# A change to a kernel

A Trainium2 kernel in raw Bass. Each change is traced through the code before it is run; then its result is given, and at the end why.

## The inputs

The reference program's inputs, by name, type and shape:

~~~text
x: float32 [64, 32, 256]
ctx_1024: float32 [64, 257, 256]
mask_Bx1xS2_ik1: int32 [64, 1, 257]
L0_xattn_Wq: float32 [256, 256]
L0_xattn_bq: float32 [256]
L0_xattn_Wk: float32 [256, 256]
L0_xattn_bk: float32 [256]
L0_xattn_Wv: float32 [256, 256]
L0_xattn_bv: float32 [256]
L0_xattn_Wo: float32 [256, 256]
L0_xattn_bo: float32 [256]
L0_xattn_g0: float32 [256]
L0_xattn_beta0: float32 [256]
L0_attn_W_q: float32 [256, 256]
L0_attn_W_k: float32 [256, 256]
L0_attn_W_v: float32 [256, 256]
L0_attn_W_b: float32 [256, 4]
L0_attn_conv_w_q: float32 [256, 4]
L0_attn_conv_w_k: float32 [256, 4]
L0_attn_conv_w_v: float32 [256, 4]
L0_attn_fir_short_w: float32 [4, 64, 3]
L0_attn_fir_long_w: float32 [4, 64, 31]
L0_attn_W_fuse1: float32 [1024, 512]
L0_attn_b_fuse1: float32 [512]
L0_attn_W_fuse2: float32 [512, 16]
L0_attn_b_fuse2: float32 [16]
L0_attn_others_log_tau: float32 [4]
L0_attn_norm_w: float32 [64]
L0_attn_W_o: float32 [256, 256]
L0_ffn_W1: float32 [8, 1024, 256]
L0_ffn_W2: float32 [8, 256, 1024]
L0_ffn_Wr: float32 [8, 256]
L1_xattn_Wq: float32 [256, 256]
L1_xattn_bq: float32 [256]
L1_xattn_Wk: float32 [256, 256]
L1_xattn_bk: float32 [256]
L1_xattn_Wv: float32 [256, 256]
L1_xattn_bv: float32 [256]
L1_xattn_Wo: float32 [256, 256]
L1_xattn_bo: float32 [256]
L1_attn_Wq: float32 [1024, 256]
L1_attn_Wk: float32 [256, 256]
L1_attn_Wv: float32 [256, 256]
L1_attn_Wo: float32 [256, 1024]
L1_attn_q_norm_w: float32 [64]
L1_attn_k_norm_w: float32 [64]
L1_ffn_gate_w: float32 [16, 256]
L1_ffn_bias_e: float32 [16]
L1_ffn_up_w: float32 [16, 128, 256]
L1_ffn_down_w: float32 [16, 256, 128]
L1_ffn_shared_up: float32 [512, 256]
L1_ffn_shared_down: float32 [256, 512]
~~~

## The kernel

This version passes the check below. Parts that the changes do not touch are left out, as marked.

~~~python
from contextlib import ExitStack
import numpy as np
import concourse.bass as bass
from concourse import mybir
F32 = mybir.dt.float32
F32R = mybir.dt.float32r
I32 = mybir.dt.int32
ALU = mybir.AluOpType
ACT = mybir.ActivationFunctionType
AX = mybir.AxisListType
P = 128
B, L, D = 64, 32, 256
DC = D // P
NK = 257
ROWS = B * L
NT = ROWS // P
NP = NT // 2
BT = P // L
NG = ROWS // 512
E0, FC0 = 8, 8
BLOCK = 256
TOP_BLOCKS = ROWS // BLOCK
BLOCKS = (2 * ROWS + E0 * (BLOCK - 1)) // BLOCK
CHUNKS = BLOCKS * BLOCK // P
KV = 2 * NK + 2 * D
AHEAD = (2, 29, 9, 12, 12)
class Sig:
    def __init__(self, sem, held):
        self.sem, self.held, self.raised = sem, held, 0
    def up(self, by=1):
        self.raised += by
        return self.sem, by
    def at(self, n):
        return self.sem, self.held + n
class Layer:
    def __init__(self, K, tag, side="left"):
        self.K, self.tag, self.side, self.ctx, self.sigs = K, tag, side, ExitStack(), []
    def __enter__(self):
# ... lines 39 to 44 stand in the diff
        self.ctx.close()
    def sb(self, name, shape, dt=F32):
        return self.ctx.enter_context(self.K.nc.sbuf_tensor(f"{self.tag}_{name}", shape, dt, side=self.side))
    def sig(self, who, name):
        spare = self.K.spare.get(who)
        sem, held = spare.pop(0) if spare else (self.K.new_sem(f"{who}_{self.tag}_{len(self.sigs)}_{name}"), 0)
        s = Sig(sem, held)
        self.sigs.append((who, s))
        return s
    def sigs_of(self, who, names):
        return [self.sig(who, n) for n in names.split()]
class Room(Layer):
    def __init__(self, Y, tag):
        super().__init__(Y.K, tag, Y.side)
        self.Y = Y
    def sig(self, who, name):
        return self.Y.sig(who, name)
class Kern:
    def __init__(self, nc, ctx, ins, out):
        self.nc, self.ctx, self.ins, self.out, self.spare = nc, ctx, ins, out, {}
    def new_sem(self, name):
        return self.ctx.enter_context(self.nc.semaphore(name))
    def sb(self, name, shape, dt=F32):
        return self.ctx.enter_context(self.nc.sbuf_tensor(name, shape, dt))
def product3(e, out, w, x, start, stop):
    (wh, wl), (xh, xl) = w, x
    e.matmul(out, wh, xh, start=start, stop=False)
    e.matmul(out, wh, xl, start=False, stop=False)
    return e.matmul(out, wl, xh, start=False, stop=stop)
def features(w):
    return w.rearrange("(c p) m -> p c m", p=P)
def cols(t, width=P):
    return slice(t * width, (t + 1) * width)
def copy(e, out, src):
    if e.engine == mybir.EngineType.Activation:
        return e.activation(out, src, ACT.Copy)
    return e.tensor_copy(out, src)
def add_bias(e, out, src, bias):
# ... lines 83 to 87 left out
        self.K = Y.K
# ... lines 89 to 91 left out
        K = self.K
# ... lines 93 to 95 left out
        K = self.K
# ... lines 97 to 107 left out
    def act(self, e):
        K = self.K
        e.wait_ge(*self.var.at(1))
        e.activation(K.std[:, :], K.std[:, :], ACT.Sqrt).then_inc(*self.root.up())
class NormTranspose:
    RING = 8
    def __init__(self, Y, xnT=None, logits=None, rows=None):
        self.K, self.xnT, self.logits, self.rows = Y.K, xnT, logits, rows
# ... lines 116 to 128 left out
        K = self.K
# ... lines 130 to 140 left out
        K = self.K
# ... lines 142 to 166 left out
    def act(self, e, beside=None):
        K = self.K
        for t in range(NT):
            e.wait_ge(*self.tr.at(t + 1))
            if self.logits and self.passing and t >= self.RING:
                e.wait_ge(*self.mm.at((t - self.RING) // 4 + 1))
            e.activation(self.passed(t) if self.passing else self.xnT[:, :, cols(t)],
                         K.ps[:, t % 2, 0:D].rearrange("p (c n) -> p c n", c=DC), ACT.Copy).then_inc(*self.ev.up())
            if beside:
                beside(t)
        if self.logits:
            e.wait_ge(*self.mm.at(NG))
            e.activation(self.raw[:, :], K.ps[:, 2, :], ACT.Copy).then_inc(*self.out.up())
class KvPlace:
    def __init__(self, Y, at, name):
        self.at, self.st, self.used = at, Y.sig("dma", name), 0
    def free(self, e):
        if self.used:
            e.wait_ge(*self.st.at(16 * self.used))
    def store(self, e, out):
        e.dma_start(out, self.at).then_inc(*self.st.up(16))
        self.used += 1
class KeysAhead:
    SLOTS = 3
    def __init__(self, Y):
        self.K, self.Y = Y.K, Y
        self.w, self.bk = Y.sb("w", [P, 2, DC, D]), Y.sb("bk", [P, DC])
        self.ctx = places(Y.sb("ctx", [P, self.SLOTS, DC, NK]))
# ... lines 195 to 197 left out
        self.own = [KvPlace(Y, at, f"kv{n}") for n, at in enumerate(places(Y.sb("kv", [P, 2, KV])))]
# ... lines 199 to 205 left out
    def load(self, e, b):
        s = b % self.SLOTS
        e.dma_start(self.ctx[s], self.K.ins["ctxT"][b, :, :].rearrange("(c p) k -> p c k", p=P)).then_inc(*self.ld_c[s].up(16))
    def begin(self, e):
# ... lines 210 to 212 left out
        for b in range(self.SLOTS):
            self.load(e, b)
    def pe(self, e, n):
        for j in range(self.formed, min(self.formed + n, self.last)):
# ... lines 217 to 219 left out
            ctx, out = self.ctx[s], self.K.ps[:, banks[(j - first) % many], :]
# ... lines 221 to 226 left out
            if part < 2:
                for c in range(DC):
                    done = e.matmul(out[:, 0:NK], self.w[:, 0, c, cols(part)], ctx[:, c, :], start=(c == 0), stop=(c == DC - 1))
            else:
                for t in range(2):
                    for c in range(DC):
                        done = e.matmul(out[:, cols(t, D)], ctx[:, c, cols(t)], self.w[:, 1, c, :],
# ... lines 234 to 236 left out
    def wait_taken(self, e):
        e.wait_ge(*self.ev.at(self.formed))
    def act(self, e, n):
        for j in range(self.taken, min(self.taken + n, self.last)):
            b, part = divmod(j, 3)
            first, banks, kv = self.host_of(j)
            place = kv[(b - first // 3) % len(kv)]
            src = self.K.ps[:, banks[(j - first) % len(banks)], :]
            e.wait_ge(*self.mm.at(j + 1))
            if part == 0:
                place.free(e)
            if part < 2:
                done = e.activation(place.at[:, cols(part, NK)], src[:, 0:NK], ACT.Identity, bias=self.bk[:, part:part + 1])
            else:
                done = e.activation(place.at[:, 2 * NK:KV], src, ACT.Copy)
            done.then_inc(*self.ev.up())
            self.taken = j + 1
            if part == 2:
                if b + self.SLOTS < B:
                    self.load(e, b + self.SLOTS)
                e.wait_ge(*self.ev.at(j + 1))
                place.store(e, self.K.kv[b])
def places(t):
    return [t[:, s] for s in range(t.shape[1])]
class FeatureGemm:
    def __init__(self, Y, name, w, inT, finish):
        self.K, self.w, self.inT, self.finish = Y.K, w, inT, finish
        self.mm = Y.sig("pe", name)
        self.ev = [Y.sig(who, f"{name}{m}") for m, (who, _) in enumerate(finish)]
    def pe(self, e):
        for g in range(NG):
            for m in range(DC):
                if g >= 2:
                    e.wait_ge(*self.ev[m].at(g - 1))
                for k in range(DC):
                    done = e.matmul(self.K.ps[:, 2 * (g % 2) + m, :], self.w[:, k, cols(m)], self.inT[:, k, cols(g, 512)],
                                    start=(k == 0), stop=(k == DC - 1))
                done.then_inc(*self.mm.up())
    def take(self, e, who):
        for g in range(NG):
            for m, (own, emit) in enumerate(self.finish):
                if own == who:
                    e.wait_ge(*self.mm.at(2 * g + m + 1))
                    emit(e, g, self.K.ps[:, 2 * (g % 2) + m, :]).then_inc(*self.ev[m].up())
    def wait_taken(self, e):
        for s in self.ev:
            e.wait_ge(*s.at(NG))
class OutputRows:
    def __init__(self, Y, name, inT, w, kc):
        self.K, self.inT, self.w, self.kc = Y.K, inT, w, kc
        self.mm, self.ev = Y.sig("pe", name), Y.sig("dve", name)
    def pe(self, e):
        for t in range(NT):
            if t >= 4:
                e.wait_ge(*self.ev.at(t - 3))
            for k in range(self.kc):
                done = e.matmul(self.K.ps[:, t % 4, 0:D], self.inT[:, k, cols(t)], self.w[:, k, :],
                                start=(k == 0), stop=(k == self.kc - 1))
            done.then_inc(*self.mm.up())
# ... lines 296 to 304 left out
        K.x_loaded, K.masks_loaded = [q.at(16) for q in loaded], shapes.at(32)
# ... lines 306 to 313 left out
        K.load_rest = rest
        with K.nc.Block() as block:
            @block.sync
            def _(e):
                rows(e, 0)
            @block.gpsimd
            def _(e):
                e.memset(K.ident[:, :], 0.0).then_inc(*zero.up())
                e.wait_ge(*zero.at(1))
                e.affine_select(out=K.ident[:, :], in_=K.ident[:, :], compare_op=ALU.not_equal, fill=1.0, base=0,
                                pattern=[[-1, P]], channel_multiplier=1)
def cross_attention_0(K):
    I = K.ins
    KS, GT = 4, 4
    K.front = DeltaWeights(K)
    A = K.keys
    A.host(AHEAD[0], (6, 7), A.own)
    with Layer(K, "a0") as Y:
        sb = Y.sb
# ... lines 333 to 350 left out
        l_key, l_val = ([Y.sig("dma", f"{n}{s}") for s in range(KS)] for n in ("keys", "values"))
# ... lines 352 to 364 left out
        with K.nc.Block() as block:
            @block.sync
            def _(e):
                def keys(t):
# ... lines 369 to 380 left out
                def values(t):
# ... lines 382 to 384 left out
                    for c in range(2):
                        e.dma_start(ctxR[:, s, c, :, :], I["ctx"][at, cols(c), :].rearrange(
                            "b p d -> p b d")).then_inc(*l_val[s].up(16))
                    e.dma_start(ctxL[:, s, :, :], I["ctx"][at, NK - 1:NK, :].rearrange(
# ... lines 389 to 393 left out
                keys(0)
# ... lines 395 to 401 left out
                for t in range(1, NT):
                    keys(t)
                    masks(t)
                    values(t)
                K.front.load(e)
                K.keys.begin(e)
            @block.gpsimd
            def _(e):
                e.wait_ge(*ld_vo.at(80))
                for t in range(NT):
                    s = t % 2
                    e.wait_ge(*l_msk[s].at(64 * (t // 2 + 1)))
                    if t >= 2:
                        e.wait_ge(*v_sm.at(t - 1))
                    e.tensor_scalar(off[:, s, :], mask[:, s, :], 0.0, -1e9, ALU.is_equal, ALU.mult).then_inc(*p_off.up())
                    e.wait_ge(*p_off.at(t + 1))
                    e.tensor_scalar(keep[:, s, :], off[:, s, :], 0.0, None, ALU.is_equal).then_inc(*p_keep.up())
                    e.wait_ge(*v_xn.at(t + 1))
                    e.tensor_tensor(K.x[:, t, :], K.x[:, t, :], beta0[:, :], ALU.add).then_inc(*p_beta.up())
            @block.tensor
            def _(e):
# ... lines 423 to 467 left out
                def scores(t):
# ... lines 469 to 476 left out
                    for c in range(DC):
                        for b in range(BT):
                            own = slice(at.start + L * b, at.start + L * b + L)
                            done = e.matmul(K.ps[L * b:L * b + L, s, 0:NK], kqT[:, g, c, own], ctxT[:, k, c, b, :],
# ... lines 481 to 491 left out
                def weigh(t):
# ... lines 493 to 499 left out
                    for c in range(2):
                        for b, own in enumerate(lanes):
                            e.matmul(K.ps[own, 3, 0:D], prT[:, s, c, own], ctxR[:, k, c, b, :], start=(c == 0), stop=False)
                    for b, own in enumerate(lanes):
                        done = e.matmul(K.ps[own, 3, 0:D], prL[:, s, own], ctxL[:, k, b, :], start=False, stop=True)
# ... lines 505 to 542 left out
                A.pe(e, 3 * AHEAD[0])
# ... lines 544 to 668 left out
            def _(e):
# ... lines 670 to 715 left out
                A.act(e, 3 * AHEAD[0] - 2)
# ... lines 717 to 724 left out
    src, at, rows = n % 2, (SHORT, SHORT + LONG)[n // 2], cols(half, ROWS // 2)
    return e.activation(F[:, 2 + n, rows], F[:, src, rows], ACT.Copy, scale=fir[:, src, at - 1:at])
def later_tap(e, F, fir, half, n, sh):
    src, at, rows = n % 2, (SHORT, SHORT + LONG)[n // 2], cols(half, ROWS // 2)
# ... lines 729 to 731 left out
class DeltaWeights:
    def __init__(self, K):
        self.K = K
        self.Y = Y = Layer(K, "b0w", "right")
# ... lines 736 to 738 left out
    def load(self, e):
        I = self.K.ins
        for j, n in enumerate("qkv"):
            e.dma_start(self.wqkv[:, j, :, :], features(I["L0_attn_W_" + n])).then_inc(*self.loaded.up(16))
        e.dma_start(self.conv[:, :, :, :], I["L0_attn_conv"]).then_inc(*self.loaded.up(16))
def delta_attention(K):
    I = K.ins
    wqkv, conv, ld_1 = K.front.wqkv, K.front.conv, K.front.loaded
    with Layer(K, "b0") as Y:
        sb = Y.sb
# ... lines 749 to 766 left out
        A = K.keys
        A.host(AHEAD[1], (6, 7), A.own)
# ... lines 769 to 781 left out
                def _(e):
                    e.dma_start(wb[:, :, :], features(I["L0_attn_W_b32"])).then_inc(*ld_b.up(16))
                    e.dma_start(fir[:, :, :], I["L0_attn_fir"]).then_inc(*ld_f.up(16))
                    e.dma_start(bf1[:, :], I["L0_attn_b_fuse1"]).then_inc(*ld_2.up(16))
                    e.dma_start(f2[:, :, :], features(I["L0_attn_W_fuse2"])).then_inc(*ld_2.up(16))
                    e.dma_start(bf2[:, :], I["L0_attn_b_fuse2"].partition_broadcast(P)).then_inc(*ld_2.up(16))
                    e.dma_start(ltau[:, :], I["L0_attn_others_log_tau"].partition_broadcast(P)).then_inc(*ld_2.up(16))
                    e.dma_start(nw[:, :], I["L0_attn_norm_w"]).then_inc(*ld_2.up(16))
                    e.dma_start(wo[:, :, :], features(I["L0_attn_W_o"])).then_inc(*ld_2.up(16))
# ... lines 791 to 860 left out
                def _(e):
                    for g in range(NG):
                        for c in range(4):
                            e.wait_ge(*a_silu.at(6 * g + c + 3))
                            if g >= 2:
                                e.wait_ge(*t_n.at(g - 1))
                            x = qk[:, c, cols(g, 512)]
                            e.tensor_tensor(sq[:, g % 2, c, :], x, x, ALU.mult).then_inc(*p_sq.up())
# ... lines 869 to 968 left out
        K.front.Y.close()
# ... lines 970 to 975 left out
        sb = Y.sb
        AS = sb("AS", [P, NT, 2, H0, L])
        A, M = (sb(n, [P, 2, L, L]) for n in "AM")
# ... lines 979 to 1208 left out
            def _(e):
                ahead.pe(e, 4)
            @block.scalar
            def _(e):
                e.activation(tau[:, :], ltau[:, :], ACT.Exp).then_inc(*a_tau.up())
                e.activation(raw[:, :, :], lg[:, :, :, 3], ACT.Sigmoid).then_inc(*a_sig.up())
                e.wait_ge(*v_sub.at(1))
                e.activation(oth[:, :, :, :], oth[:, :, :, :], ACT.Exp).then_inc(*a_exp.up())
                ahead.act(e, 4)
# ... lines 1218 to 1288 left out
            def _(e):
                for t in range(NT):
                    if t >= 2:
                        e.wait_ge(*v_a0.at(t - 1))
                    e.tensor_tensor(by_head(pm[:, t % 2, 3, :]), by_head(dr[:, t, :]), gate(t, 2), ALU.mult).then_inc(*p_p3.up())
            @block.scalar
            def _(e):
                for t in range(NT):
                    e.wait_ge(*v_a1.at(t + 1))
                    if t >= 2:
                        e.wait_ge(*v_ss.at(t - 1))
                    e.activation(sq[:, t % 2, :], dr[:, t, :], ACT.Square).then_inc(*a_sq.up())
                    ahead.act(e, 2 if t % 2 or t == 0 else 1)
                e.wait_ge(*v_eps.at(1))
                e.activation(ss[:, :, :], ss[:, :, :], ACT.Sqrt).then_inc(*a_root.up())
                for t in range(NT):
                    s = t % 2
                    e.wait_ge(*t_oT.at(t + 1))
                    if t >= 2:
                        e.wait_ge(*t_o.at(t - 1))
                    e.activation(xs[:, s, :, :], K.ps[:, 4 + s, 0:D].rearrange("p (c n) -> p c n", c=DC),
                                 ACT.Copy, scale=nw[:, 0:1]).then_inc(*a_oT.up())
                K.norms["f0"].act(e)
# ... lines 1312 to 1348 left out
        _, T, n = p.shape
# ... lines 1350 to 1383 left out
def experts_0(K):
    I = K.ins
    E, FC, H = E0, FC0, BLOCK // P
    WIDE, RING, TAIL = FC0 * D, 4, 6
    with Layer(K, "f0") as Y:
        sb = Y.sb
        kv1 = KvPlace(Y, sb("kv1", [P, KV])[:, :], "kv1")
# ... lines 1391 to 1398 left out
        with Room(Y, "f0r") as Z:
# ... lines 1400 to 1403 left out
            own = Z.sb("own", [P, 2, NT, E])
# ... lines 1405 to 1416 left out
            A = K.keys
            A.host(AHEAD[2], (6, 7), A.own + [kv1])
# ... lines 1419 to 1424 left out
            (v_max, v_sub, v_sum, v_inv, v_p, v_ch, v_count, v_over, v_blocks, v_under, v_base, v_last, v_at, v_own, v_slot,
             v_passed, v_row, v_own2, v_gate, v_tot, v_inv2) = Z.sigs_of(
                "dve", "max sub sum inv p ch count over blocks under base last at own slot passed row own2 gate tot inv2")
# ... lines 1428 to 1444 left out
        A = K.keys
        kv2, kv3 = (KvPlace(Y, at, f"kv{n + 2}") for n, at in enumerate(
            places(place1[:, 0:2 * KV].rearrange("p (s n) -> p s n", s=2))))
        A.host(AHEAD[3], (0, 1, 2, 3), A.own + [kv2, kv3, kv1])
        assert AHEAD[3] % 5 == 2
# ... lines 1450 to 1452 left out
        with K.nc.Block() as block:
# ... lines 1454 to 1511 left out
            def _(e):
                e.dma_start(wr[:, :, :], features(I["L0_ffn_Wr32"])).then_inc(*ld_r.up(16))
                for t in range(NT):
                    e.wait_ge(*T.xn.at(t + 1))
                    e.dma_start(K.rows[cols(t), :], xr[:, t, :]).then_inc(*st_r.up(16))
                for j in range(BLOCKS):
                    e.wait_ge(*a_y.at(j + 1))
                    e.dma_start(K.outs[j * BLOCK:(j + 1) * BLOCK, :].rearrange("(n p) d -> p n d", p=P),
                                yo[:, j % 2, :, :]).then_inc(*st_y[j % 2].up(16))
            @block.tensor
            def _(e):
# ... lines 1523 to 1574 left out
                A.pe(e, 3 * AHEAD[2] - 22)
# ... lines 1576 to 1584 left out
                A.pe(e, 3 * AHEAD[3])
            @block.scalar
            def _(e):
# ... lines 1588 to 1601 left out
                A.act(e, 3 * AHEAD[2] - 10)
# ... lines 1603 to 1626 left out
                A.act(e, 3 * AHEAD[3] - TAIL)
                K.norms["a1"].act(e)
                A.act(e, TAIL)
                for place in (kv1, kv2, kv3):
                    place.free(e)
            @block.vector
            def _(e):
# ... lines 1634 to 1678 left out
                for k in range(2):
                    e.scalar_tensor_tensor(own[:, k, :, :], rank[:, :, :], float(k), at[:, :, :],
# ... lines 1681 to 1685 left out
                e.tensor_reduce(slot_f[:, :], own[:, :, :, :].rearrange("p k t e -> p (k t) e"), AX.X, ALU.add).then_inc(*v_slot.up())
# ... lines 1687 to 1709 left out
                    e.tensor_tensor(at_lane[:, n:n + 8, :], K.lanes.unsqueeze(1).to_broadcast([P, 8, P]),
                                    lane[:, n:n + 8].unsqueeze(2).to_broadcast([P, 8, P]), ALU.is_equal).then_inc(*v_at_lane.up())
                for k in range(2):
                    e.scalar_tensor_tensor(own[:, k, :, :], rank[:, :, :], float(k), rl[:, :, :],
                                           ALU.is_equal, ALU.mult).then_inc(*v_own2.up())
                e.wait_ge(*t_named.at(1))
                e.tensor_scalar(token[:, :], K.ps[:, 1, 0:CHUNKS], float(ROWS // 2), None, ALU.add).then_inc(*v_token.up())
                e.wait_ge(*v_own2.at(2))
                e.tensor_reduce(gate[:, :], own[:, :, :, :].rearrange("p k t e -> p (k t) e"), AX.X, ALU.add).then_inc(*v_gate.up())
                e.wait_ge(*v_gate.at(1))
                e.tensor_tensor(tot[:, :], gate[:, 0:NT], gate[:, NT:2 * NT], ALU.add).then_inc(*v_tot.up())
                e.wait_ge(*v_tot.at(1))
                e.reciprocal(tot[:, :], tot[:, :]).then_inc(*v_inv2.up())
                e.wait_ge(*v_inv2.at(1))
                e.tensor_tensor(gates[:, :, :], gate[:, :].rearrange("p (k t) -> p k t", k=2),
                                tot[:, :].unsqueeze(1).to_broadcast([P, 2, NT]), ALU.mult).then_inc(*v_gates.up())
                low1(0)
                e.wait_ge(*v_gates.at(1))
                turned(0)
                for j in range(BLOCKS):
                    if j and j + 1 < BLOCKS:
                        turned(j + 1)
                    for q in range(4):
                        e.wait_ge(*a_h.at(4 * j + q + 1))
                        e.tensor_tensor(h[1][:, j % 2, 2 * q:2 * q + 2, :], hr[:, q, :, :], h[0][:, j % 2, 2 * q:2 * q + 2, :].bitcast(F32),
                                        ALU.subtract).then_inc(*v_l.up())
                    if j + 1 < BLOCKS:
                        low1(j + 1)
                    if j == 0:
                        turned(1)
                    low2(j)
                for t in range(NT):
                    e.wait_ge(*ld_g[t % RING].at(32 * (t // RING + 1)))
                    for k in range(2):
                        if k:
                            e.wait_ge(*v_x.at(2 * t + 1))
                        e.scalar_tensor_tensor(K.x[:, t, :], yg[:, t % RING, k, :], gates[:, k, t:t + 1], K.x[:, t, :],
                                               ALU.mult, ALU.add).then_inc(*v_x.up())
# ... lines 1748 to 1754 stand in the diff
        wq, wv, wo = (sb(n, [P, DC, D]) for n in ("wq", "wv", "wo"))
        bq, bv = (sb(n, [P, DC]) for n in ("bq", "bv"))
        bo = sb("bo", [P, D])
        qb = sb("qb", [P, DC, B, 2, L])
        kv = sb("kv", [P, RV, KV])
        vL = sb("vL", [HG, 2, LB, D])
        pr = sb("pr", [P, 3, HG, NK])
# ... lines 1762 to 1767 stand in the diff
        oT = xnT
        def load(e, b):
            e.dma_start(kv[:, b % RV, :], K.kv[b]).then_inc(*ld_kv[b % RV].up(16))
        with Layer(K, "a1q") as Z:
# ... lines 1772 to 1778 stand in the diff
            def queries(e, g, ps, m):
                for p in range(2):
                    done = e.tensor_scalar(qb[:, m, 16 * g:16 * g + 16, p, :], ps.rearrange("p (b l) -> p b l", l=L),
                                           bq[:, m:m + 1], K.quarter[:, p:p + 1], ALU.add, ALU.mult)
                return done
            Q = FeatureGemm(Z, "q", wq, xnT, [("dve", lambda e, g, ps, m=m: queries(e, g, ps, m)) for m in range(DC)])
            p_zero = Z.sig("pool", "zero")
            v_vl = Z.sig("dve", "vl")
            t_vl = Z.sig("pe", "vl")
            with K.nc.Block() as block:
                @block.sync
                def _(e):
                    for w, n in ((wv, "Wv"), (wq, "Wq"), (wo, "Wo")):
                        e.dma_start(w[:, :, :], features(I[f"L1_xattn_{n}T"])).then_inc(*ld.up(16))
                    e.dma_start(cl[:, :, :], features(I["ctxLT"])).then_inc(*ld.up(16))
                    for w, n in ((bq, "bq"), (bv, "bv")):
                        e.dma_start(w[:, :], I["L1_xattn_" + n]).then_inc(*ld.up(16))
                    e.dma_start(bo[:, :], I["L1_xattn_bo"].partition_broadcast(P)).then_inc(*ld.up(16))
                    for b in range(RV):
                        load(e, b)
                    e.wait_ge(*v_vl.at(HG))
                    e.dma_start(K.vlast, vlm[:, :, :]).then_inc(*d_vl.up(16))
                    e.wait_ge(*d_vl.at(16))
                    for j in range(2):
                        e.dma_start(vL[:, j, :, :], K.vlast[cols(j, LB)].rearrange("b r d -> r b d")).then_inc(*ld_v[j].up(16))
                @block.tensor
                def _(e):
                    A.pe(e, 2)
                    T.pe(e, lambda t: A.pe(e, 1))
                    e.wait_ge(*ld.at(112))
                    for c in range(DC):
                        done = e.matmul(K.ps[0:B, 4, 0:D], cl[:, c, :], wv[:, c, :], start=(c == 0), stop=(c == DC - 1))
                    done.then_inc(*t_vl.up())
                    for c in range(DC):
                        done = e.matmul(K.ps[:, 5, 0:D], bv[:, c:c + 1].to_broadcast([P, P]), wo[:, c, :],
# ... lines 1814 to 1828 stand in the diff
                @block.vector
                def _(e):
                    T.dve(e)
                    e.wait_ge(*p_zero.at(1))
                    e.wait_ge(*t_vl.at(1))
                    for r in range(HG):
                        own = cols(r, L)
                        e.tensor_copy(vlm[:, r, :].rearrange("b (c f) -> b c f", c=DC)[:, :, own],
                                      K.ps[0:B, 4, 0:D].rearrange("b (c f) -> b c f", c=DC)[:, :, own]).then_inc(*v_vl.up())
# ... lines 1838 to 1844 stand in the diff
        v_T, v_mx, v_half, v_oT, v_inv, v_x = Y.sigs_of("dve", "T mx half oT inv x")
        p_pr, p_bo = Y.sigs_of("pool", "pr bo")
        def has(b):
            return 0 <= b < B
        def bank(b, r):
            return (HG * b + r) % SB
        def kT(b, c):
            return kv[:, b % RV, cols(c, NK)]
# ... lines 1853 to 1869 stand in the diff
                    e.tensor_tensor(K.x[:, t, :], K.x[:, t, :], bo[:, :], ALU.add).then_inc(*p_bo.up())
                for b in range(B):
                    e.wait_ge(*v_inv.at(b + 1))
                    e.tensor_tensor(pr[:, b % 3, :, :], pr[:, b % 3, :, :],
                                    inv[:, b % 2, :].unsqueeze(2).to_broadcast([P, HG, NK]), ALU.mult).then_inc(*p_pr.up())
                    t = b // BT + 2
                    if b % BT == 0 and t < NT:
                        e.tensor_tensor(K.x[:, t, :], K.x[:, t, :], bo[:, :], ALU.add).then_inc(*p_bo.up())
                    if b >= 2 * LB and b % BT:
                        K.next.piece(e, (b - 2 * LB) // BT * (BT - 1) + b % BT - 1)
            @block.tensor
            def _(e):
                def turn_last(b):
                    e.wait_ge(*p_pr.at(b + 1))
                    if b:
                        e.wait_ge(*a_TL.at(b))
                        e.wait_ge(*v_oT.at(b))
                    e.transpose(K.ps[0:HG, 7, P:2 * P], pr[:, b % 3, :, NK - 1], K.ident[:, :]).then_inc(*t_TL.up())
                def scores(b):
                    e.wait_ge(*ld_kv[b % RV].at(16 * (b // RV + 1)))
                    if b:
                        e.wait_ge(*a_e.at(HG * b - HG + 2))
                    for c in range(DC):
                        for r in range(HG):
                            own = slice(L * r, L * r + L)
                            done = e.matmul(K.ps[64 * c:64 * c + 64, bank(b, r), 0:NK],
                                            qb[own, c, b, :, :].rearrange("p h q -> p (h q)"), kT(b, c)[own, :], start=True, stop=True)
                    done.then_inc(*t_S.up())
                def turn_probs(b, t):
                    e.wait_ge(*p_pr.at(b + 1))
                    if t:
                        e.wait_ge(*a_T.at(b + 1))
                    elif b:
                        e.wait_ge(*v_T.at(b))
                    for r in range(HG):
                        done = e.transpose(K.ps[:, 6, cols(r)], pr[:, b % 3, r, cols(t)], K.ident[:, :])
                    done.then_inc(*t_T.up())
                def weigh(b):
                    s = b // LB % 2
                    e.wait_ge(*a_T.at(b + 1))
                    e.wait_ge(*v_T.at(b + 1))
                    e.wait_ge(*a_TL.at(b + 1))
                    e.wait_ge(*ld_v[s].at(16 * (b // LB // 2 + 1)))
                    for c in range(DC):
                        for t in range(3):
                            for r in range(HG):
                                out, own = K.ps[L * r:L * r + L, 7, cols(c, 64)], slice(P * c + L * r, P * c + L * r + L)
                                if t < 2:
                                    done = e.matmul(out, v(b, t)[:, own], prT[:, b % 2, t, r, cols(c, 64)], start=(t == 0), stop=False)
                                else:
                                    done = e.matmul(out, vL[:, s, b % LB, own], prL[:, b % 2, cols(c, 64)], start=False, stop=True)
                    done.then_inc(*t_P.up())
                def outputs(t):
                    e.wait_ge(*v_oT.at(BT * t + BT))
                    e.wait_ge(*a_e.at(HG * B))
                    if t >= 4:
                        e.wait_ge(*v_x.at(t - 3))
                    for c in range(DC):
                        done = e.matmul(K.ps[:, t % 4, 0:D], oT[:, c, cols(t)], wo[:, c, :], start=(c == 0), stop=(c == DC - 1))
                    done.then_inc(*t_O.up())
# ... lines 1930 to 1935 stand in the diff
                        turn_probs(i - 2, 0)
                    if has(i - 3):
                        weigh(i - 3)
                    if i == B:
                        for t in range(4):
                            outputs(t)
                    if has(i - 2):
                        turn_probs(i - 2, 1)
                for t in range(4, NT):
                    outputs(t)
            @block.scalar
            def _(e):
                def exponents(b):
                    e.wait_ge(*v_mx.at(b + 1))
                    if b >= 2:
                        e.wait_ge(*v_inv.at(b - 1))
                    if b >= 3:
                        e.wait_ge(*t_TL.at(b - 2))
                        e.wait_ge(*t_T.at(2 * b - 4))
                    for r in range(HG):
                        e.activation(pr[:, b % 3, r, :], K.ps[:, bank(b, r), 0:NK], ACT.Exp, bias=neg[:, b % 2, r:r + 1],
                                     accum_out=tot[:, b % 2, r:r + 1]).then_inc(*a_e.up())
                def turned(b):
                    e.wait_ge(*t_T.at(2 * b + 1))
                    if b >= 2:
                        e.wait_ge(*t_P.at(b - 1))
                    e.activation(prT[:, b % 2, 0, :, :], K.ps[:, 6, :].rearrange("p (g n) -> p g n", g=HG), ACT.Copy).then_inc(*a_T.up())
                def turned_last(b):
                    e.wait_ge(*t_TL.at(b + 1))
                    if b >= 2:
                        e.wait_ge(*t_P.at(b - 1))
                    e.activation(prL[:, b % 2, :], K.ps[0:HG, 7, P:2 * P], ACT.Copy).then_inc(*a_TL.up())
# ... lines 1968 to 1973 stand in the diff
                        turned(i - 2)
                K.norms["s"].act(e)
            @block.vector
            def _(e):
                def inverses(b):
                    e.wait_ge(*a_e.at(HG * b + HG))
                    if b >= 2:
                        e.wait_ge(*p_pr.at(b - 1))
                    e.reciprocal(inv[:, b % 2, :], tot[:, b % 2, :]).then_inc(*v_inv.up())
                def weighed(b):
                    e.wait_ge(*t_P.at(b + 1))
                    if b:
                        e.wait_ge(*v_oT.at(b))
                    out = K.ps[:, 7, 0:P].rearrange("p (c h q) -> p c h q", c=DC, h=2)
                    e.tensor_scalar(half[:, :, :], out[:, :, 0, :], K.parity[:, 0:1], None, ALU.mult).then_inc(*v_half.up())
                    e.wait_ge(*v_half.at(b + 1))
                    e.scalar_tensor_tensor(oT[:, :, cols(b, L)], out[:, :, 1, :], K.parity[:, 1:2], half[:, :, :],
                                           ALU.mult, ALU.add).then_inc(*v_oT.up())
                def maxima(b):
                    e.wait_ge(*t_S.at(b + 1))
                    if b >= 2:
                        e.wait_ge(*a_e.at(HG * b - HG))
                    first = bank(b, 0)
                    pieces = [(0, HG)] if first + HG <= SB else [(0, SB - first), (SB - first, HG)]
                    for lo, hi in pieces:
                        at = (first + lo) % SB
                        done = e.tensor_reduce(neg[:, b % 2, lo:hi], K.ps[:, at:at + hi - lo, 0:NK], AX.X, ALU.max, negate=True)
                    done.then_inc(*v_mx.up())
                def turned(b):
                    e.wait_ge(*t_T.at(2 * b + 2))
                    if b >= 2:
                        e.wait_ge(*t_P.at(b - 1))
                    e.tensor_copy(prT[:, b % 2, 1, :, :], K.ps[:, 6, :].rearrange("p (g n) -> p g n", g=HG)).then_inc(*v_T.up())
                def residual(t):
                    e.wait_ge(*t_O.at(t + 1))
                    e.wait_ge(*p_bo.at(t + 1))
                    e.tensor_tensor(K.x[:, t, :], K.x[:, t, :], K.ps[:, t % 4, 0:D], ALU.add).then_inc(*v_x.up())
                for i in range(B + 3):
                    if has(i):
                        maxima(i)
                    if has(i - 1):
                        inverses(i - 1)
                    if has(i - 3):
                        weighed(i - 3)
                    if has(i - 2):
                        turned(i - 2)
                for t in range(NT):
                    residual(t)
# ... lines 2022 to 2028 stand in the diff
    def __init__(self, K):
        self.K = K
        self.Y = Y = Layer(K, "sqw", "right")
        self.ws = [Y.sb(f"w{n}", [P, DC, 3 * 512], F32R) for n in "HL"]
        self.cw, self.sw = (Y.sb(n, [P, self.HT, self.W]) for n in ("cw", "sw"))
        self.eps = Y.sb("eps", [P, 1])
        self.Z = Z = Layer(K, "sqr", "right")
        self.w = Z.sb("w", [P, DC, 3 * 512])
        self.rope, self.nw = (Z.sb(n, [P, 2, self.W]) for n in ("rope", "nw"))
        self.ld, self.ld_w = Z.sigs_of("dma", "rope w")
        self.hi = Z.sig("pool", "hi")
    def load(self, e):
        I = self.K.ins
        e.dma_start(self.w[:, :, :], features(I["L1_attn_WqkvT"])).then_inc(*self.ld_w.up(16))
        e.dma_start(self.rope[:, :, :], I["rope"]).then_inc(*self.ld.up(16))
        for n, x in enumerate("qk"):
            e.dma_start(self.nw[:, n, :], I[f"L1_attn_{x}_norm_w"].partition_broadcast(P)).then_inc(*self.ld.up(16))
    def piece(self, e, n):
        halves = [slice(0, 32), slice(32, 64)]
        if n < 12:
            m = n % 6
            at = (slice(0, P), m // 3, cols(m % 3, 512))
            if n == 0:
                e.wait_ge(*self.ld_w.at(16))
            if n < 6:
                e.tensor_copy(self.ws[0][at], self.w[at]).then_inc(*self.hi.up())
            else:
                e.wait_ge(*self.hi.at(m + 1))
                e.tensor_tensor(self.ws[1][at], self.w[at], self.ws[0][at].bitcast(F32), ALU.subtract)
        elif n < 15:
            lo, hi = ((0, 8), (8, self.HQ), (self.HQ, self.HT))[n - 12]
            k, heads = lo // self.HQ, [P, hi - lo, self.W]
            if n == 12:
                e.wait_ge(*self.ld.at(48))
            e.tensor_tensor(self.cw[:, lo:hi, :], self.rope[:, 0:1, :].to_broadcast(heads),
                            self.nw[:, k:k + 1, :].to_broadcast(heads), ALU.mult)
        elif n < 19:
# ... lines 2066 to 2072 left out
    def end(self):
        self.Z.close()
def self_attention(K):
    I = K.ins
    HQ, HT, W = 16, 20, 64
    with Layer(K, "s") as Y:
        sb = Y.sb
# ... lines 2080 to 2088 left out
        with Layer(K, "sq") as Z:
            ws, cw, sw, eps = K.next.ws, K.next.cw, K.next.sw, K.next.eps
# ... lines 2091 to 2110 left out
                def _(e):
                    e.dma_start(wo[:, :, :], features(I["L1_attn_WoT"])).then_inc(*ld_o.up(16))
# ... lines 2113 to 2265 left out
        K.next.Y.close()
        K.second = SecondWeights(K)
# ... lines 2268 to 2280 left out
        with K.nc.Block() as block:
            @block.tensor
            def _(e):
                def scores(t):
# ... lines 2285 to 2288 left out
                    for c in range(8):
                        for r in range(2):
                            rows = slice(W * r, W * r + W)
                            for b in range(BT):
                                own, at = slice(L * b, L * b + L), cols(BT * t + b, L)
                                done = e.matmul(K.ps[own, 2 * (t % 2) + r, L * c:L * c + L], qkT[rows, c, at],
# ... lines 2295 to 2326 left out
            def _(e):
                for t in range(NT + 2):
                    if t >= 2:
                        u, s = t - 2, t % 2
                        e.wait_ge(*t_O.at(u + 1))
                        if u >= 2:
                            e.wait_ge(*t_W.at(u - 1))
                        for lo in (0, 2):
                            e.activation(two_batches(oTs[0], s, lo), weighed(lo), ACT.Copy).then_inc(*a_o.up())
                    if t < NT:
                        e.wait_ge(*p_rq.at(t + 1))
                        e.activation(flat(sc, t % 2), flat(sc, t % 2), ACT.Exp).then_inc(*a_ex.up())
                K.norms["g"].act(e)
# ... lines 2340 to 2361 left out
            def _(e):
                K.second.load_router(e)
                for x in range(K.second.SLOTS):
                    K.second.load(e, x)
# ... lines 2366 to 2418 left out
class SecondWeights:
    EXPERTS, SHARED, SLOTS = 16, 4, 6
    def __init__(self, K):
        self.K = K
        self.Y = Y = Layer(K, "gw", "right")
# ... lines 2424 to 2431 left out
        I = self.K.ins
        e.dma_start(self.wr[:, :, :], features(I["L1_ffn_gate_w32"])).then_inc(*self.ld_r.up(16))
        e.dma_start(self.bias[:, :], I["L1_ffn_bias_e"].partition_broadcast(P)).then_inc(*self.ld_r.up(16))
    def load(self, e, x):
        I, s, n = self.K.ins, x % 2, self.order[x]
        if x >= 2:
            e.wait_ge(*self.made.at(x - 1))
        e.dma_start(self.raw[:, s, 0:D].rearrange("p (c f) -> p c f", c=DC),
                    I["L1_ffn_upT"][n, :, :].rearrange("(c p) f -> p c f", p=P)).then_inc(*self.ld_w[s].up(16))
        e.dma_start(self.raw[:, s, D:2 * D], I["L1_ffn_downT"][n, :, :]).then_inc(*self.ld_w[s].up(16))
# ... lines 2442 to 2501 left out
def experts_1(K):
    I = K.ins
    F = K.second
    E, SH, WS, HS, RING = F.EXPERTS, F.SHARED, F.SLOTS, 12, 8
# ... lines 2506 to 2516 left out
    with Layer(K, "g") as Y:
        sb = Y.sb
# ... lines 2519 to 2530 left out
        with K.nc.Block() as block:
            @block.sync
            def _(e):
                for x in range(WS, EA):
                    F.load(e, x)
                out = K.out.rearrange("(t p) d -> p t d", p=P)
                for g in range(NG):
                    e.wait_ge(*v_y.at(outputs_of(len(jobs) - NG + g)))
                    e.dma_start(out[:, cols(g, 4), :], K.x[:, cols(g, 4), :]).then_inc(*stored.up(16))
                e.wait_ge(*stored.at(16 * NG))
            @block.gpsimd
            def _(e):
                for t in range(NT):
                    e.wait_ge(*a_ev.at(t + 1))
                    e.tensor_copy(xnH[:, :, cols(t)], ring[:, t % RING, :, :]).then_inc(*p_high.up())
                for x in range(WS, EA):
                    e.wait_ge(*t_y.at(outputs_at(x - WS)))
                    F.split(e, x)
# ... lines 2549 to 2722 left out
        F.Y.close()
LAYERS = [cross_attention_0, delta_attention, experts_0, cross_attention_1, self_attention, experts_1]
def program(nc, ins, out):
    with ExitStack() as ctx:
        K = Kern(nc, ctx, ins, out)
        K.x = K.sb("x", [P, NT, D])
        K.xnb = K.sb("xnb", [P, 2, D])
        K.bn = K.sb("bn", [P, NT, 6])
        K.mv = K.sb("mv", [P, NT, 2])
        K.std = K.sb("std", [P, NT])
        K.rstd = K.sb("rstd", [P, NT])
        K.ident = K.sb("ident", [P, P])
        K.masks = K.sb("masks", [P, MASK_COLS])
        K.before = K.sb("before", [P, 16, 16])
        K.pairs = nc.dram_tensor("pairs", (NT, P, 2, H0, L), F32, kind="Internal").ap()
        K.turned = nc.dram_tensor("turned", (2, P, L, L), F32, kind="Internal").ap()
        K.rows = nc.dram_tensor("rows", (ROWS, D), F32, kind="Internal").ap()
        K.kv = nc.dram_tensor("kv", (B, P, KV), F32, kind="Internal").ap()
        K.vlast = nc.dram_tensor("vlast", (B, 4, D), F32, kind="Internal").ap()
        K.outs = nc.dram_tensor("outs", (BLOCKS * BLOCK, D), F32, kind="Internal").ap()
        at = MASK_AT
        K.causal, K.headsel = (K.masks[:, at[n][0]:at[n][1]] for n in ("causal", "headsel"))
        K.under, K.ones, K.steps, K.turns, K.lane, K.lanes, K.chunks = (
            K.masks[:, at[n][0]:at[n][1]] for n in ("under", "ones", "steps", "turns", "lane", "lanes", "chunks"))
        K.parity, K.quarter = (K.masks[:, at[n][0]:at[n][1]] for n in ("parity", "quarter"))
        K.ps = ctx.enter_context(nc.psum_tensor("ps", [P, 8, 512], F32))
        with Layer(K, "ln") as Y:
            K.norms = {name: RowStats(Y, name) for name in ("b0", "f0", "a1", "s", "g")}
            K.keys = KeysAhead(Layer(K, "kv", "right"))
# ... lines 2752 to 2771 left out
    at, n = {}, 0
    for k, v in parts.items():
        at[k] = (n, n + v.shape[1])
# ... lines 2775 to 2789 left out
def kernel(**inputs):
# ... lines 2791 to 2793 left out
    laid = {
        "x": a["x"].reshape(ROWS, D),
        "ctx": a["ctx_1024"],
# ... lines 2797 to 2828 left out
    up = np.concatenate([a["L1_ffn_up_w"], a["L1_ffn_shared_up"].reshape(4, P, D)], axis=0)
# ... lines 2830 to 2846 left out
    return r.results[0]["out_0"].reshape(B, L, D)
~~~

## The check

Each version is built for the chip and then run in the instruction-level simulator with its race detector on. The run must end, and the outputs must be finite and agree with the reference within bounds. A version can fail by a data race, a semaphore race, a deadlock, NaN or inf, wrong values, a read of memory that it has not written, or a refusal by the build. The simulator fills memory that was never written with NaN and refuses most reads of bytes that still belong to an earlier tile.

## Change 1, to the kernel above

~~~diff
--- before.py
+++ after.py
@@ -39,6 +39,8 @@
         return self
     def __exit__(self, *_):
         self.close()
+    def leave(self):
+        self.ctx.close()
     def close(self):
         for who, s in self.sigs:
             self.K.spare.setdefault(who, []).append((s.sem, s.held + s.raised))
@@ -1748,7 +1750,7 @@
                     K.norms["a1"].tile(e, t, v_x.at(2 * t + 2))
 def cross_attention_1(K):
     I = K.ins
-    HG, RV, LB, SB = 4, 6, 8, 6
+    HG, RV, LB, SB, RAMP = 4, 6, 8, 6, 4
     with Layer(K, "a1") as Y:
         sb = Y.sb
         xnT = sb("xnT", [P, DC, ROWS])
@@ -1762,6 +1764,7 @@
         prT = sb("prT", [P, 2, 2, HG, P])
         prL = sb("prL", [HG, 2, P])
         half = sb("half", [P, 2, L])
+        kv1 = KvPlace(Y, sb("kv1", [P, KV])[:, :], "kvout")
         neg, tot, inv = (sb(n, [P, 2, HG]) for n in ("neg", "tot", "inv"))
         ld_v = [Y.sig("dma", f"vL{s}") for s in range(2)]
         ld_kv = [Y.sig("dma", f"kv{s}") for s in range(RV)]
@@ -1772,7 +1775,6 @@
             cl = Z.sb("cl", [P, DC, B])
             vlm = Z.sb("vlm", [B, HG, D])
             A = K.keys
-            kv1 = KvPlace(Z, Z.sb("kv1", [P, KV])[:, :], "kv1")
             A.host(AHEAD[4], (6, 7), A.own + [kv1])
             ld, d_vl = Z.sigs_of("dma", "w vl")
             T = NormTranspose(Z, xnT)
@@ -1814,15 +1816,14 @@
                                         start=(c == 0), stop=(c == DC - 1))
                     done.then_inc(*t_vl.up())
                     e.wait_ge(*T.ev.at(NT))
-                    A.pe(e, 3 * AHEAD[4] - 18)
+                    A.pe(e, 3 * AHEAD[4] - 18 - RAMP)
+                    A.wait_taken(e)
                     Q.pe(e)
                 @block.scalar
                 def _(e):
                     A.act(e, 2)
                     T.act(e, lambda t: A.act(e, 1))
-                    A.act(e, 3 * AHEAD[4] - 18)
-                    for place in A.own + [kv1]:
-                        place.free(e)
+                    A.act(e, 3 * AHEAD[4] - 18 - RAMP)
                 @block.gpsimd
                 def _(e):
                     e.memset(vlm[:, :, :], 0.0).then_inc(*p_zero.up())
@@ -1838,7 +1839,7 @@
                     e.wait_ge(*t_vl.at(2))
                     e.tensor_tensor(bo[:, :], bo[:, :], K.ps[:, 5, 0:D], ALU.add)
                     Q.take(e, "dve")
-        K.keys.Y.close()
+        K.keys.Y.leave()
         K.next = SelfWeights(K)
         t_TL, t_P, t_S, t_T, t_O = Y.sigs_of("pe", "TL P S T O")
         a_T, a_TL, a_e = Y.sigs_of("act", "T TL e")
@@ -1853,17 +1854,6 @@
         def v(b, t):
             return kv[:, b % RV, 2 * NK + D * t:2 * NK + D * t + D]
         with K.nc.Block() as block:
-            @block.sync
-            def _(e):
-                for b in range(RV, B):
-                    e.wait_ge(*t_P.at(b - RV + 1))
-                    load(e, b)
-                    done = b - RV + 1
-                    j = done // LB + 1
-                    if done % LB == 0 and 2 <= j < B // LB:
-                        e.dma_start(vL[:, j % 2, :, :], K.vlast[cols(j, LB)].rearrange("b r d -> r b d")).then_inc(*ld_v[j % 2].up(16))
-                    if done == LB:
-                        K.next.load(e)
             @block.gpsimd
             def _(e):
                 for t in range(2):
@@ -1930,6 +1920,10 @@
                 for i in range(B + 3):
                     if has(i):
                         scores(i)
+                    if i < 2:
+                        A.pe(e, 2)
+                    if i == 2:
+                        A.wait_taken(e)
                     if has(i - 3):
                         turn_last(i - 3)
                     if has(i - 2):
@@ -1968,6 +1962,8 @@
                 for i in range(B + 3):
                     if has(i - 1):
                         exponents(i - 1)
+                    if i < 3:
+                        A.act(e, (1, 2, 1)[i])
                     if has(i - 3):
                         turned_last(i - 3)
                     if has(i - 2):
@@ -2022,7 +2018,21 @@
                     if t:
                         K.norms["s"].tile(e, t - 1, v_x.at(t))
                 K.norms["s"].tile(e, NT - 1, v_x.at(NT))
+            @block.sync
+            def _(e):
+                for b in range(RV, B):
+                    e.wait_ge(*t_P.at(b - RV + 1))
+                    load(e, b)
+                    done = b - RV + 1
+                    j = done // LB + 1
+                    if done % LB == 0 and 2 <= j < B // LB:
+                        e.dma_start(vL[:, j % 2, :, :], K.vlast[cols(j, LB)].rearrange("b r d -> r b d")).then_inc(*ld_v[j % 2].up(16))
+                    if done == LB:
+                        for place in A.own + [kv1]:
+                            place.free(e)
+                        K.next.load(e)
         K.next.end()
+        K.keys.Y.close()
 class SelfWeights:
     HQ, HT, W = 16, 20, 64
     PIECES = 20
~~~

### Trace

1. Hunks in order.
 - `Layer.leave()` closes only the SBUF stack, not the signal list.
 - `RAMP = 4` is a new constant.
 - `kv1` moves from layer `a1q` to layer `a1`: `[P, KV]` plus one DMA signal.
 - In the `a1q` block, PE and ACT form and take 4 fewer jobs, PE gains `A.wait_taken(e)`, and ACT loses three `place.free` waits.
 - `K.keys.Y.close()` becomes `leave()`, and the real `close()` comes after `K.next.end()`.
 - The sync body moves last in the main block and gains `place.free` before `K.next.load(e)`.
 - PE gains `A.pe(e, 2)` at i=0 and 1, and `A.wait_taken` at i=2 (banks 6, 7).
 - ACT gains `A.act(e, (1, 2, 1)[i])`.

2. Job counts. `AHEAD` sums to 2+29+9+12+12 = 64 batches. The last host covers b = 52..63, jobs 156..191. In `a1q`, ACT takes 2, then 16 in the callback (`for t in range(NT)`), then 36-18-4 = 14. That is 32, so `taken` = 188. The callback loop of `T.pe` is left out, but its old total 2+n+18 with the same constant 18 fits n = 16, so `formed` = 188. In the main block PE adds 2+2 and ACT adds 1+2+1. Both end at 192, so every job is formed and taken.

3. Does the added `A.wait_taken` in `a1q` stall? It waits for `ev.at(188)`. ACT takes jobs up to 187 there, needing only `mm`, its own `ev`, and store completions in `place.free`. None depends on `Q.pe`, which follows the wait. No cycle.

4. Main block, jobs by hand. Banks are `banks[(j - first) % 2]`: 188 on bank 6, 189 on 7, 190 on 6, 191 on 7. Job 188 is b=62 part 2, and 189..191 are b=63 parts 0..2.
 - PE i=0: `scores(0)`, then jobs 188, 189. Both banks were emptied by the wait in step 3.
 - ACT i=0: job 188 waits `mm.at(189)`, writes place (62-52)%3 = 1, and stores `K.kv[62]`.
 - PE i=1: `scores(1)` waits `a_e.at(2)`. ACT i=1 runs `exponents(0)` first, so this is met. Jobs 190, 191 then follow.
 - ACT i=1: job 189 has part 0, place 11%3 = 2, which is `kv1`; `free` waits for its earlier store. Then job 190 waits `mm.at(191)`.

5. Can jobs 190 and 191 wait on ACT while ACT waits on them? The bank-reuse wait is in the omitted lines 217-226. The natural need is job 188 taken before 190, and 189 before 191. ACT takes 188 at i=0 and 189 before it asks for 190. Nothing in that order closes a loop.

6. PE i=2: `scores(2)` waits `a_e.at(6)`, met by two exponents of batch 1. ACT i=2 runs `exponents(1)`, which waits `v_mx.at(2)`. DVE emits `maxima(1)` before `inverses(0)`, and it needs only `scores(1)`. ACT then takes job 191 with `mm.at(192)`, already issued at PE i=1. Only afterwards does ACT reach `turned(0)`, which waits on `t_T`. PE's `ev.at(192)` is therefore reachable before `turn_probs(0, 0)`. No deadlock.

7. PSUM overlap. Scores use banks 0..5 (`SB` = 6). Bank 6 is otherwise first written by `turn_probs(0, 0)` at i=2, and bank 7 by `turn_last(0)` at i=3. Both follow `if i == 2: A.wait_taken(e)`, which covers job 191. The Trainium skill says any two engines on one bank and quadrant collide; here ACT's reads of 6 and 7 are complete before the new use starts. DVE touches bank 6 only after `t_T` and bank 7 only after `t_P`. Closed.

8. Freed SBUF. After `leave()`, `SelfWeights` may lie on `A.w`, `A.bk`, `A.ctx` and `A.own`, while jobs 188..191 still use them. Who first writes the new names? `__init__` emits nothing. The DMA writes come from `K.next.load(e)` at `done == LB`, b = 13, after `t_P.at(8)`. `weigh(7)` comes after all A matmuls on PE, and the skill says matmuls start and complete in program order, so reads of `A.w` and `A.ctx` have ended.

9. ACT's last accesses of `A.bk` and `A.own`: ACT waits `ev.at(j + 1)` before `place.store`. The sync queue waits for the store semaphores of all three places before `K.next.load`. The final store, of `K.kv[63]`, follows ACT's wait for `ev.at(192)`, so its completion also covers the last `bk` read. The DMA reads of `A.own` end with the same full counts.

10. Pool writes to `ws`: the first `piece` is at b = 17 (`b >= 2 * LB and b % BT`), n = 0, and waits `ld_w.at(16)`. That DMA was issued after the waits of step 9. Later pieces for `cw` and the rest follow on Pool, ordered after that wait. Each read of `w`, `rope` and `nw` waits for its load: `ld_w.at(16)` and `ld.at(48)`, with 3 loads of 16 on `ld`. No stale or unwritten read appears.

11. Does `place.free` in sync see the final count? `used` is a build-time counter. Sync is now the last body traced, after ACT's `A.act` calls, so all stores are counted. Had it stayed first, the count would miss the stores of b = 62 and 63. Each place has at most one store in flight, because `part == 0` frees it first, so no partial increments from two DMAs can meet a wait.

12. DRAM `K.kv`. Removing the frees at the end of `a1q` leaves stores outstanding. Main loads b = 6..12 precede the new waits. Those rows date from earlier hosts whose places were freed: `own` again by jobs of b = 52, 53 in `a1q`, and `kv1`, `kv2`, `kv3` at the end of `experts_0`. The load of b = 13 itself is also an old row. Rows 52..63 are loaded long after b = 13, when every store count is full. Loads 62 and 63 are closed by the same waits.

13. Signals. `close()` of the keys layer runs once, after all its `raised` values are final; the second `ctx.close()` finds an empty stack. During `SelfWeights` the keys' semaphores are absent from `spare`, so other spares or new ones serve. The semaphore total cannot be formed, and growth is a few at most. The new `kvout` semaphore is returned by `a1` only after sync waited for it.

14. Space. In main, `a1` is 16384+6144+16+1024+32768+24624+16384+12336+8192+1024+256+4104+96 = 123352 bytes. `K.next` is 24576+10240+4+12288+1024 = 48132. Printed globals without masks are 20608. The sum is 192092 against about 212992, leaving about 20900 for masks and small stats. `MASK_COLS` is not printed, but would have to approach 5000 columns. In `a1q` the move of `kv1` is neutral.

15. Weighing. Nothing found fails. The riskiest access is the use of `A.w`, `A.ctx` and `A.own` after their space was given to `SelfWeights`. It closes by `e.wait_ge(*t_P.at(b - RV + 1))` at b = 13 with `place.free(e)` just before `K.next.load(e)`. Left over are the omitted waits in `A.pe`, the mask size, and whether the builder accepts handles after release. The forecast is a pass.

Verdict before the run: it passes the check (chance of passing: 86 in 100).

### Result

The version passed the check. It also gave the right result on a Trainium2 chip.

## Why change 1 passed

A near version failed with a data race:

~~~text
RaceCondition: Single-core race (core 0)
WRITE(sqw_wH) without proper synchronization with prior op READ(kv_kv) that updates dma_kv_7_kv1 to 400, but this WRITE only waited on dma_kv_7_kv1 >= 384. The prior op is SDMA packets on HWDGE queue of Activation (qActDynamicHW) engines 0,1,2,3,4,5,6,7,8,9,10,11,12,13,14,15 (#123 on engine 0).
Prior Instruction I-15584 : ACT DMACopy wait:S[act_kv_5_kv]>=189 out=[dt.float32@kv_set+8142336:[[1026, 128], [1, 1026]]] in=[dt.float32@kv_kv_set+1026:[[2052, 128], [1, 1026]]] queue=qActDynamicHW mode=Copy oob_is_err=True cce_op=AluOpType.bypass single_packet=False ant_dge_precooked=True  update:S[dma_kv_7_kv1]+=16
[cut]
~~~

From that version to this one:

~~~diff
--- before.py
+++ after.py
@@ -1855,17 +1855,4 @@
             return kv[:, b % RV, 2 * NK + D * t:2 * NK + D * t + D]
         with K.nc.Block() as block:
-            @block.sync
-            def _(e):
-                for b in range(RV, B):
-                    e.wait_ge(*t_P.at(b - RV + 1))
-                    load(e, b)
-                    done = b - RV + 1
-                    j = done // LB + 1
-                    if done % LB == 0 and 2 <= j < B // LB:
-                        e.dma_start(vL[:, j % 2, :, :], K.vlast[cols(j, LB)].rearrange("b r d -> r b d")).then_inc(*ld_v[j % 2].up(16))
-                    if done == LB:
-                        for place in A.own + [kv1]:
-                            place.free(e)
-                        K.next.load(e)
             @block.gpsimd
             def _(e):
@@ -2032,4 +2019,17 @@
                         K.norms["s"].tile(e, t - 1, v_x.at(t))
                 K.norms["s"].tile(e, NT - 1, v_x.at(NT))
+            @block.sync
+            def _(e):
+                for b in range(RV, B):
+                    e.wait_ge(*t_P.at(b - RV + 1))
+                    load(e, b)
+                    done = b - RV + 1
+                    j = done // LB + 1
+                    if done % LB == 0 and 2 <= j < B // LB:
+                        e.dma_start(vL[:, j % 2, :, :], K.vlast[cols(j, LB)].rearrange("b r d -> r b d")).then_inc(*ld_v[j % 2].up(16))
+                    if done == LB:
+                        for place in A.own + [kv1]:
+                            place.free(e)
+                        K.next.load(e)
         K.next.end()
         K.keys.Y.close()
~~~

The riskiest point is `A.own`. `K.keys.Y.leave()` gives its space to `SelfWeights` while jobs 188 to 191 still run. `place.free(e)` before `K.next.load(e)` guards it, but the target is `16 * self.used`, a Python counter read when the line is traced. That rule comes from the code. The sync body now stands after ACT's body, so every `place.store` has raised `used`.

The near version traced the same sync body first. Its message names the store to offset 8142336 = 62 * 128 * 1026, row 62, from `kv_kv` at 1026. This is `A.own[1]`, waiting for 189, which is job 188. That store brings the semaphore to 400 = 16 * 25. The wait traced before it asked only for 384 = 16 * 24. The write to `sqw_wH` (likely Pool's `tensor_copy` in `piece`) could thus overtake the read.

PSUM holds because `A.wait_taken(e)` at `i == 2` precedes the first `turn_probs` and `turn_last`. ACT takes job 191 before its `turned(0)`, so that wait can be met.

The trace in hindsight. The forecast was right. Step 11 decided it: `used` is a build-time counter, and a sync body traced first "would miss the stores of b = 62 and 63". The message confirms b = 62, with 384 against 400. For `kv1` and b = 63 the code says the same, but the message does not name that pair. Step 2 inferred the 16 callback jobs from left-out lines. Step 5 rested on the unseen bank-reuse wait in `A.pe`, and step 14 left `MASK_COLS` open. The pass settles the doubts about those waits, the space and using handles after `leave()` in the simulator, and the correct result on the chip agrees with it.

To carry over. When a wait must see the final count and its target comes from a Python counter raised as instructions are emitted, check that the waiting engine's body is traced after every body that raises it, especially where the wait guards memory already handed to another tensor.
